# A change to a kernel

A Trainium2 kernel in Tile. Each change is traced through the code before it is run; then its result is given, and at the end why.

## The inputs

From the reference program:

~~~python
kernel_name = 'mk_flamingo_gated_d2_seqx_r4_0fbf85'
~~~

The reference program's inputs, by name, type and shape:

~~~text
x: float32 [4, 512, 256]
ctx_1024: float32 [4, 512, 256]
g_xattn: float32 [2]
g_ffn: float32 [2]
L0_xattn_Wq: float32 [256, 256]
L0_xattn_bq: float32 [256]
L0_xattn_Wk: float32 [256, 256]
L0_xattn_bk: float32 [256]
L0_xattn_Wv: float32 [256, 256]
L0_xattn_bv: float32 [256]
L0_xattn_Wo: float32 [256, 256]
L0_xattn_bo: float32 [256]
L0_ffn_W1: float32 [1024, 256]
L0_ffn_b1: float32 [1024]
L0_ffn_W2: float32 [256, 1024]
L0_ffn_b2: float32 [256]
L1_xattn_Wq: float32 [256, 256]
L1_xattn_Wk: float32 [256, 256]
L1_xattn_Wv: float32 [256, 256]
L1_ffn_W_router: float32 [256, 4]
L1_ffn_W1: float32 [4, 256, 1024]
L1_ffn_b1: float32 [4, 1024]
L1_ffn_Wo: float32 [1024, 256]
L1_ffn_bo: float32 [256]
L1_ffn_ln_gamma: float32 [256]
L1_ffn_ln_beta: float32 [256]
~~~

## The kernel

This version passes the check below. Lines that stand in the diff are not repeated here, as marked.

~~~python
from contextlib import ExitStack
import numpy as np
import concourse.bass as bass
import concourse.tile as tile
from concourse import mybir
from concourse.bass import ts
from concourse.masks import make_identity
from concourse._compat import with_exitstack
F32 = mybir.dt.float32
AF = mybir.ActivationFunctionType
# ... lines 11 to 396 stand in the diff
    i = {name: np.asarray(v) for name, v in inputs.items()}
# ... lines 398 to 417 stand in the diff
                i["L1_ffn_bo"], i["L1_ffn_ln_gamma"], i["L1_ffn_ln_beta"],
            ]
        ),
        "gates": np.concatenate([i["g_xattn"], i["g_ffn"]]),
        "w10": i["L0_ffn_W1"].T,
        "b10": i["L0_ffn_b1"].reshape(NF, P).T,
        "w20": i["L0_ffn_W2"].T,
        "wr": i["L1_ffn_W_router"],
        "w1e": i["L1_ffn_W1"],
        "b1e": i["L1_ffn_b1"],
        "wo1": i["L1_ffn_Wo"],
    }
    nc = _bacc.Bacc("TRN2", target_bir_lowering=False, num_devices=1)
    arrays, aps = {}, {}
    for name, v in a.items():
        arrays[f"in_{name}_dram"] = np.ascontiguousarray(v)
        aps[name] = nc.dram_tensor(f"in_{name}_dram", v.shape, F32, kind="ExternalInput").ap()
    out = nc.dram_tensor("out_dram", (B, S, D), F32, kind="ExternalOutput").ap()
    with tile.TileContext(nc) as tc:
        flamingo_kernel(tc, aps, out)
    r = _run(nc, [arrays], core_ids=[0])
    return r.results[0]["out_dram"]
~~~

## The check

Each version is built for the chip and then run in the instruction-level simulator with its race detector on. The run must end, and the outputs must be finite and agree with the reference within bounds. A version can fail by a data race, a semaphore race, a deadlock, NaN or inf, wrong values, a read of memory that it has not written, or a refusal by the build. The simulator fills memory that was never written with NaN and refuses most reads of bytes that still belong to an earlier tile. Tile gives a tile its slot at its first write; tiles of one tag take their slots in the order in which the code first writes them, while other ready work may be reordered; a deadlock over slots is found when the kernel is built.

## Change 1, to the kernel above

~~~diff
--- before.py
+++ after.py
@@ -11,386 +11,558 @@
 ALU = mybir.AluOpType
 AX = mybir.AxisListType
 PSUM = bass.MemoryType.PSUM
+ET = mybir.EngineType
 P = 128
 B, S, D = 4, 512, 256
 H, DK = 16, 16
 NT = S // P
 NC = D // P
-NG, HG = 4, 4
+HG = 4
 HP = 32
 VW = DK + 1
 FF, NF = 1024, 8
 NE = 4
 SCALE = 1.0 / np.sqrt(DK)
 DECAY = 0.1
-LAG = 3
+AHEAD = 5
+SPARE = (DK, 0)
 @with_exitstack
 def flamingo_kernel(ctx: ExitStack, tc: tile.TileContext, t: dict, out: bass.AP):
     nc = tc.nc
+    ctx.enter_context(
+        tc.manual_schedule(engines={ET.PE, ET.DVE, ET.Activation, ET.Pool})
+    )
     const = ctx.enter_context(tc.tile_pool(name="const", bufs=1))
     wts = ctx.enter_context(tc.tile_pool(name="wts", bufs=1))
-    act = ctx.enter_context(tc.tile_pool(name="act", bufs=2))
     sml = ctx.enter_context(tc.tile_pool(name="sml", bufs=4))
-    ps2 = ctx.enter_context(tc.tile_pool(name="ps2", bufs=3, space=PSUM))
-    ps1 = ctx.enter_context(tc.tile_pool(name="ps1", bufs=2, space=PSUM))
-    def pair_psum(name):
-        return ps2.tile([P, 2, 512], F32, tag="pair", name=name)
+    ps = ctx.enter_context(tc.tile_pool(name="ps", bufs=7, space=PSUM))
+    pso = ctx.enter_context(tc.tile_pool(name="pso", bufs=1, space=PSUM))
     def bank_psum(name):
-        return ps1.tile([P, 512], F32, tag="bank", name=name)
+        return ps.tile([P, 512], F32, tag="bank", name=name)
     x = [const.tile([P, NT, D], F32, tag=f"x{b}", name=f"x{b}") for b in range(B)]
     cT = [const.tile([P, NC, S], F32, tag=f"cT{b}", name=f"cT{b}") for b in range(B)]
     def load_batch(b):
         nc.sync.dma_start(out=x[b], in_=t["x"][b].rearrange("(n p) d -> p n d", p=P))
         nc.scalar.dma_start(out=cT[b], in_=t["ctxT"][b].rearrange("(c p) s -> p c s", p=P))
     def load_attn(layer):
-        wq = wts.tile([P, NC, NG * P], F32, tag="wq", name=f"wq{layer}")
-        wk = wts.tile([P, NC, NG * P], F32, tag="wk", name=f"wk{layer}")
-        wv = wts.tile([P, NC, D], F32, tag="wv", name=f"wv{layer}")
-        for w, src in ((wq, "wq"), (wk, "wk"), (wv, "wv")):
+        got = []
+        for src in ("wq", "wk", "wv"):
+            w = const.tile([P, NC, D], F32, tag=f"{src}{layer}", name=f"{src}{layer}")
             nc.sync.dma_start(out=w, in_=t[f"{src}{layer}"].rearrange("(c p) f -> p c f", p=P))
-        return wq, wk, wv
+            got.append(w)
+        return got
     load_batch(0)
-    attn_w = load_attn(0)
-    wo0 = const.tile([P, NC, D], F32, tag="wo0", name="wo0")
-    nc.scalar.dma_start(out=wo0, in_=t["wo0"].rearrange("(c p) f -> p c f", p=P))
-    qkb = const.tile([P, 3, NG], F32, tag="qkb", name="qkb")
-    nc.scalar.dma_start(out=qkb, in_=t["qkb"].rearrange("r p g -> p r g"))
+    attn_w = [load_attn(0)]
+    qkb = const.tile([P, 2, NC], F32, tag="qkb", name="qkb")
+    nc.scalar.dma_start(out=qkb, in_=t["qkb"].rearrange("r p t -> p r t"))
+    half = const.tile([P, 2], F32, tag="half", name="half")
+    nc.scalar.dma_start(out=half, in_=t["half"])
+    ext = const.tile([P, 2, 2, NT], F32, tag="ext", name="ext")
+    nc.scalar.dma_start(out=ext, in_=t["ext"])
     rows = const.tile([P, 6, D], F32, tag="rows", name="rows")
     nc.scalar.dma_start(out=rows, in_=t["rows"].partition_broadcast(P))
     bv0, bo0, b20, bo1, gam1, bet1 = (rows[:, i, :] for i in range(6))
     gates = const.tile([P, 4], F32, tag="gates", name="gates")
     nc.scalar.dma_start(out=gates, in_=t["gates"].partition_broadcast(P))
+    wo0 = const.tile([P, NC, D], F32, tag="wo0", name="wo0")
+    nc.scalar.dma_start(out=wo0, in_=t["wo0"].rearrange("(c p) f -> p c f", p=P))
     b10 = const.tile([P, NF], F32, tag="b10", name="b10")
     nc.scalar.dma_start(out=b10, in_=t["b10"])
     for b in range(1, B):
         load_batch(b)
-    w1q = wts.tile([P, NC, FF], F32, tag="w1", name="w1q")
+    wff = wts.tile([P, 4 * FF], F32, tag="wff", name="wff")
+    w1q = wff[:, 0 : 2 * FF].rearrange("p (c f) -> p c f", c=NC)
+    w2q = wff[:, 2 * FF : 4 * FF].rearrange("p (c f) -> p c f", c=NF)
     nc.sync.dma_start(out=w1q, in_=t["w10"].rearrange("(c p) f -> p c f", p=P))
-    w2q = wts.tile([P, NF, D], F32, tag="w2", name="w2q")
     nc.sync.dma_start(out=w2q, in_=t["w20"].rearrange("(c p) f -> p c f", p=P))
+    attn_w.append(load_attn(1))
     wr = const.tile([P, NC, NE], F32, tag="wr", name="wr")
     nc.scalar.dma_start(out=wr, in_=t["wr"].rearrange("(c p) e -> p c e", p=P))
     b1e = const.tile([NE, FF], F32, tag="b1e", name="b1e")
     nc.scalar.dma_start(out=b1e, in_=t["b1e"])
+    wo1 = const.tile([P, NF, D], F32, tag="wo1", name="wo1")
+    nc.sync.dma_start(out=wo1, in_=t["wo1"].rearrange("(c p) f -> p c f", p=P))
     ident = const.tile([P, P], F32, tag="ident", name="ident")
     make_identity(nc, ident)
     ones = const.tile([P, P], F32, tag="ones", name="ones")
     nc.gpsimd.memset(ones, 1.0)
-    eps = const.tile([P, 2], F32, tag="eps", name="eps")
-    nc.gpsimd.memset(eps[:, 0:1], 1e-5)
-    nc.gpsimd.memset(eps[:, 1:2], 1e-12)
+    power = const.tile([P, NT], F32, tag="power", name="power")
+    nc.gpsimd.memset(power, -0.5)
     pick = const.tile([NE, NE, P], F32, tag="pick", name="pick")
     for e in range(NE):
         nc.vector.tensor_copy(pick[:, e, :], ident[:NE, e : e + 1].to_broadcast([NE, P]))
     order = const.tile([P, NT, NE], F32, tag="order", name="order")
     for e in range(NE):
         nc.gpsimd.memset(order[:, :, e : e + 1], float(NE - e))
-    dec = const.tile([P, S + (NT - 1) * P], F32, tag="dec", name="dec")
+    tg = const.tile([P, 4], F32, tag="tg", name="tg")
+    nc.scalar.activation(tg, gates, AF.Tanh)
+    gx0, gx1, gf0, gf1 = (tg[:, i : i + 1] for i in range(4))
+    dec = const.tile([P, P], F32, tag="dec", name="dec")
     nc.gpsimd.iota(
-        dec, pattern=[[1, S + (NT - 1) * P]], base=-(NT - 1) * P, channel_multiplier=-1,
-        allow_small_or_imprecise_dtypes=True,
+        dec, pattern=[[1, P]], base=0, channel_multiplier=-1, allow_small_or_imprecise_dtypes=True
     )
     nc.scalar.activation(dec, dec, AF.Abs)
     nc.scalar.activation(dec, dec, AF.Exp, scale=-DECAY)
+    for row, g in ((bo0, gx0), (b20, gf0), (gam1, gf1), (bet1, gf1)):
+        nc.vector.tensor_scalar_mul(row, row, g)
+    att = tc.tile_pool(name="att", bufs=2)
+    act = att.__enter__()
+    kpos = act.tile([P, S], F32, tag="p", name="kpos", bufs=6)
+    nc.gpsimd.iota(
+        kpos, pattern=[[1, S]], base=0, channel_multiplier=0, allow_small_or_imprecise_dtypes=True
+    )
+    bqk = const.tile([P, 2, NC, 2], F32, tag="bqk", name="bqk")
+    for i in range(2):
+        for e in range(2):
+            nc.vector.tensor_scalar_mul(bqk[:, i, :, e], qkb[:, i, :], half[:, e : e + 1])
+    kext = []
+    for tt in range(NC):
+        kext.append([])
+        for e in range(2):
+            kx = act.tile([P, S], F32, tag=f"kx{tt}{e}", name=f"kx{tt}{e}", bufs=1)
+            beta = sml.tile([P, NT], F32, tag="beta", name=f"beta{tt}{e}")
+            nc.vector.tensor_scalar(beta, ext[:, e, 1, :], bqk[:, 1, tt, e : e + 1], None, ALU.add)
+            for kt in range(NT):
+                nc.vector.tensor_scalar(
+                    kx[:, ts(kt, P)], kpos[:, ts(kt, P)], ext[:, e, 0, kt : kt + 1],
+                    beta[:, kt : kt + 1], ALU.mult, ALU.add,
+                )
+            kext[tt].append(kx)
+    kone = const.tile([P, 2], F32, tag="kone", name="kone")
+    nc.gpsimd.memset(kone, 1.0)
+    nc.vector.tensor_tensor(kone, kone, half, ALU.subtract)
     VC = H * VW + HP - VW
     v_sb = []
     for i in range(2):
-        v = const.tile([P, NT, VC + 1], F32, tag=f"v{i}", name=f"v{i}")
+        v = act.tile([P, NT, VC + 1], F32, tag=f"v{i}", name=f"v{i}", bufs=1)
         nc.gpsimd.memset(v, 0.0)
         vh = v[:, :, 0 : H * VW].rearrange("p n (h w) -> p n h w", w=VW)
         for n in range(NT):
             nc.gpsimd.memset(vh[:, n, :, DK : DK + 1], 1.0)
         v_sb.append((v, vh))
+    tok = sml.tile([P, NT], F32, tag="tokpos", name="tokpos", bufs=1)
+    nc.gpsimd.iota(
+        tok, pattern=[[-P, NT]], base=0, channel_multiplier=-1, allow_small_or_imprecise_dtypes=True
+    )
     m_sb = []
-    for i in range(2):
-        m = const.tile([P, NT, HG, HP], F32, tag=f"m{i}", name=f"m{i}")
-        nc.gpsimd.memset(m, 0.0)
-        m_sb.append(m)
-    tg = const.tile([P, 4], F32, tag="tg", name="tg")
-    nc.scalar.activation(tg, gates, AF.Tanh)
-    gx0, gx1, gf0, gf1 = (tg[:, i : i + 1] for i in range(4))
-    for row, g in ((bo0, gx0), (b20, gf0), (gam1, gf1), (bet1, gf1)):
-        nc.vector.tensor_scalar_mul(row, row, g)
-    def quantize(w, name):
-        flat = w.rearrange("p a b -> p (a b)")
+    for layer in range(2):
+        m_sb.append([])
+        for e in range(2):
+            m = act.tile([P, NT, HG, HP], F32, tag=f"m{layer}{e}", name=f"m{layer}{e}", bufs=1)
+            nc.gpsimd.memset(m, 0.0)
+            if layer == 0:
+                for n in range(NT):
+                    r = SPARE[e] + 1 + n
+                    nc.gpsimd.memset(m[:, n, :, r : r + 1], -1.0)
+                    nc.vector.tensor_copy(
+                        m[:, n, :, r + NT : r + NT + 1],
+                        tok[:, n : n + 1].unsqueeze(1).to_broadcast([P, HG, 1]),
+                    )
+            m_sb[layer].append(m)
+    def quantize(flat, name):
+        thr = sml.tile([P, 2], F32, tag="qthr", name=f"qthr_{name}")
         part = sml.tile([P, 1], F32, tag="qpart", name=f"qpart_{name}")
-        nc.vector.tensor_reduce(part, flat, AX.X, ALU.add, apply_absolute_value=True)
-        tot = bank_psum(f"qtot_{name}")
-        nc.tensor.matmul(tot[:, 0:1], lhsT=ones, rhs=part, start=True, stop=True)
-        thr = sml.tile([P, 2], F32, tag="qthr", name=f"qthr_{name}")
-        mean = sml.tile([P, 1], F32, tag="qmean", name=f"qmean_{name}")
-        nc.vector.tensor_scalar(mean, tot[:, 0:1], 1.0 / (D * FF), 1e-5, ALU.mult, ALU.add)
-        nc.vector.tensor_scalar(thr[:, 0:1], mean, 0.5, None, ALU.mult)
-        nc.vector.tensor_scalar(thr[:, 1:2], mean, -0.5, None, ALU.mult)
-        for i in range(4):
-            piece = flat[:, ts(i, 512)]
-            neg = act.tile([P, 512], F32, tag="q2", name=f"neg_{name}{i}")
-            nc.vector.tensor_scalar(neg, piece, thr[:, 1:2], None, ALU.is_lt)
-            nc.vector.scalar_tensor_tensor(piece, piece, thr[:, 0:1], neg, ALU.is_gt, ALU.subtract)
-    def layernorm(src, dst, which, name):
+        def total():
+            nc.vector.tensor_reduce(part, flat, AX.X, ALU.add, apply_absolute_value=True)
+        def limits():
+            tot = bank_psum(f"qtot_{name}")
+            nc.tensor.matmul(tot[:, 0:1], lhsT=ones, rhs=part, start=True, stop=True)
+            mean = sml.tile([P, 1], F32, tag="qmean", name=f"qmean_{name}")
+            nc.vector.tensor_scalar(mean, tot[:, 0:1], 1.0 / (D * FF), 1e-5, ALU.mult, ALU.add)
+            nc.vector.tensor_scalar(thr[:, 0:1], mean, 0.5, None, ALU.mult)
+            nc.vector.tensor_scalar(thr[:, 1:2], mean, -0.5, None, ALU.mult)
+        def piece(i):
+            def run():
+                w = flat[:, ts(i, 512)]
+                neg = act.tile([P, 512], F32, tag="neg", name=f"neg_{name}{i}", bufs=1)
+                nc.vector.tensor_scalar(neg, w, thr[:, 1:2], None, ALU.is_lt)
+                nc.vector.scalar_tensor_tensor(w, w, thr[:, 0:1], neg, ALU.is_gt, ALU.subtract)
+            return run
+        return [total, limits, *(piece(i) for i in range(4))]
+    def layernorm(src, dst, eps, name):
         mv = sml.tile([P, NT, 2], F32, tag="mv", name=f"mv_{name}")
         for n in range(NT):
             st = sml.tile([P, 6], F32, tag="st", name=f"st_{name}{n}")
             nc.vector.bn_stats(st, src[:, n, :])
             nc.vector.bn_aggr(mv[:, n, :], st)
+        var = sml.tile([P, NT], F32, tag="var", name=f"var_{name}")
+        nc.gpsimd.tensor_scalar(var, mv[:, :, 1], eps, None, ALU.add)
         rstd = sml.tile([P, NT], F32, tag="rstd", name=f"rstd_{name}")
-        nc.scalar.activation(rstd, mv[:, :, 1], AF.Sqrt, bias=eps[:, which : which + 1])
-        nc.vector.reciprocal(rstd, rstd)
+        nc.gpsimd.tensor_tensor(rstd, var, power, ALU.pow)
+        fix = sml.tile([P, NT], F32, tag="fix", name=f"fix_{name}")
+        nc.gpsimd.tensor_tensor(fix, rstd, rstd, ALU.mult)
+        nc.gpsimd.tensor_tensor(fix, fix, var, ALU.mult)
+        nc.gpsimd.tensor_scalar(fix, fix, -0.5, 1.5, ALU.mult, ALU.add)
+        nc.gpsimd.tensor_tensor(rstd, rstd, fix, ALU.mult)
         for n in range(NT):
-            nc.vector.tensor_scalar(
+            nc.gpsimd.tensor_scalar(
                 dst[:, n, :], src[:, n, :], mv[:, n, 0:1], rstd[:, n : n + 1], ALU.subtract, ALU.mult
             )
-    def transposed(src, name):
-        dst = act.tile([P, NC, S], F32, tag="xT", name=f"xT_{name}")
-        for c in range(NC):
-            pt = bank_psum(f"pt_{name}{c}")
-            for n in range(NT):
-                nc.tensor.transpose(pt[:, ts(n, P)], src[:, n, ts(c, P)], ident)
-            nc.scalar.copy(dst[:, c, :], pt)
-        return dst
-    def normed(b, name):
-        xn = act.tile([P, NT, D], F32, tag="tok", name=f"xn_{name}", bufs=3)
-        layernorm(x[b], xn, 0, name)
-        return xn, transposed(xn, name)
-    def project_v(layer, b, wv):
-        v, vh = v_sb[b % 2]
-        for n2 in range(NT // 2):
-            pv = pair_psum(f"pv{layer}_{b}{n2}")
-            for i in range(2):
-                n = 2 * n2 + i
-                for c in range(NC):
-                    nc.tensor.matmul(
-                        pv[:, i, :D], lhsT=cT[b][:, c, ts(n, P)], rhs=wv[:, c, :],
-                        start=(c == 0), stop=(c == NC - 1),
-                    )
-                to = vh[:, n, :, 0:DK]
-                of = pv[:, i, :D].rearrange("p (h d) -> p h d", d=DK)
-                if layer == 0:
-                    nc.vector.tensor_tensor(to, of, bv0.rearrange("p (h d) -> p h d", d=DK), ALU.add)
-                else:
-                    nc.vector.tensor_scalar(to, of, 0.0, None, ALU.max)
-        return v
-    def attn_first(layer, b, g, xT, wq, wk):
-        nm = f"{layer}_{b}{g}"
-        pqk = pair_psum(f"pqk{nm}")
-        for i, (w, src) in enumerate(((wq, xT), (wk, cT[b]))):
-            for c in range(NC):
-                nc.tensor.matmul(
-                    pqk[:, i, :], lhsT=w[:, c, ts(g, P)], rhs=src[:, c, :],
-                    start=(c == 0), stop=(c == NC - 1),
-                )
-        q = act.tile([P, S], F32, tag="q", name=f"q{nm}")
-        k = act.tile([P, S], F32, tag="k", name=f"k{nm}")
-        if layer == 0:
-            nc.scalar.activation(q, pqk[:, 0, :], AF.Identity, bias=qkb[:, 0, g : g + 1])
-            nc.scalar.activation(k, pqk[:, 1, :], AF.Identity, bias=qkb[:, 1, g : g + 1])
-        else:
-            nc.scalar.activation(q, pqk[:, 0, :], AF.Relu)
-            nc.scalar.activation(k, pqk[:, 1, :], AF.Relu, bias=qkb[:, 2, g : g + 1])
-        m = m_sb[g % 2]
+    def transposed(src, dst, c, name):
+        pt = bank_psum(f"pt_{name}{c}")
         for n in range(NT):
-            for h2 in range(HG // 2):
-                psc = pair_psum(f"pm{nm}{n}{h2}")
-                for i in range(2):
-                    r = (2 * h2 + i) * HP
-                    nc.tensor.matmul(
-                        psc[:, i, :], lhsT=q[r : r + DK, ts(n, P)], rhs=k[r : r + DK, :],
-                        start=True, stop=True,
-                    )
-                nc.vector.tensor_reduce(m[:, n, 2 * h2 : 2 * h2 + 2, DK], psc, AX.X, ALU.max)
-        pm = bank_psum(f"pmT{nm}")
-        for n in range(NT):
-            nc.tensor.transpose(pm[:, ts(n, P)], m[:, n].rearrange("p h w -> p (h w)"), ident)
-        q2 = act.tile([P, S], F32, tag="q2", name=f"q2{nm}")
-        nc.vector.tensor_tensor(q2, q, pm, ALU.subtract)
-        return q2, k
-    def attn_second(layer, b, g, q2, k, v, o):
-        nm = f"{layer}_{b}{g}"
-        po = bank_psum(f"po{nm}")
-        def weighted(kt, h2, p):
-            for i in range(2):
-                j = 2 * h2 + i
-                c0 = (g * HG + j) * VW
-                nc.tensor.matmul(
-                    po[j * HP : (j + 1) * HP, :], lhsT=v[:, kt, c0 : c0 + HP], rhs=p[:, i, :],
-                    start=(kt == 0), stop=(kt == NT - 1),
-                )
-        behind = []
-        for kt in range(NT):
-            for h2 in range(HG // 2):
-                psc = pair_psum(f"psc{nm}{kt}{h2}")
-                for i in range(2):
-                    r = (2 * h2 + i) * HP
-                    nc.tensor.matmul(
-                        psc[:, i, :], lhsT=k[r : r + VW, ts(kt, P)], rhs=q2[r : r + VW, :],
-                        start=True, stop=True,
-                    )
-                p = act.tile([P, 2, S], F32, tag="p", name=f"p{nm}{kt}{h2}", bufs=5)
-                nc.scalar.activation(p, psc, AF.Exp, scale=SCALE)
-                if layer == 0:
-                    d0 = (NT - 1 - kt) * P
-                    d = dec[:, d0 : d0 + S].unsqueeze(1).to_broadcast([P, 2, S])
-                    eng = nc.gpsimd if h2 == 0 else nc.vector
-                    eng.tensor_tensor(p, p, d, ALU.mult)
-                behind.append((kt, h2, p))
-                if len(behind) > LAG:
-                    weighted(*behind.pop(0))
-        for unit in behind:
-            weighted(*unit)
-        oT = act.tile([P, S], F32, tag="oT", name=f"oT{nm}")
-        nc.scalar.copy(oT, po)
-        pn = bank_psum(f"pn{nm}")
-        for n in range(NT):
-            nc.tensor.transpose(pn[:, ts(n, P)], oT[:, ts(n, P)], ident)
-        pn = pn.rearrange("p (n h w) -> p n h w", h=HG, w=HP)
-        rec = sml.tile([P, NT, HG], F32, tag="rec", name=f"rec{nm}")
-        nc.vector.reciprocal(rec, pn[:, :, :, DK])
-        if layer == 1:
-            nc.vector.tensor_scalar_mul(rec, rec, gx1)
-        ov = o[:, :, g * HG * DK : (g + 1) * HG * DK].rearrange("p n (h d) -> p n h d", d=DK)
-        for n in range(NT):
-            nc.vector.tensor_tensor(
-                ov[:, n], pn[:, n, :, 0:DK], rec[:, n].unsqueeze(2).to_broadcast([P, HG, DK]), ALU.mult
-            )
-    def attn_out(layer, b, o):
-        if layer == 1:
-            nc.gpsimd.tensor_tensor(x[b], x[b], o, ALU.add)
-            return
-        oT = transposed(o, f"o{b}")
-        nc.gpsimd.tensor_tensor(x[b], x[b], bo0.unsqueeze(1).to_broadcast([P, NT, D]), ALU.add)
-        residual(b, oT, NC, wo0, gx0, f"wo{b}")
-    def residual(b, aT, chunks, w, g, name):
-        for n2 in range(NT // 2):
-            py = pair_psum(f"py_{name}{n2}")
-            for i in range(2):
+            nc.tensor.transpose(pt[:, ts(n, P)], src[:, n, ts(c, P)], ident)
+        nc.scalar.copy(dst[:, c, :], pt)
+    def residual(b, n2, aT, chunks, w, g, name):
+        py = []
+        def half_of(i):
+            def run():
+                if i == 0:
+                    py.append(bank_psum(f"py_{name}{n2}").rearrange("p (i d) -> p i d", i=2))
                 n = 2 * n2 + i
                 for c in range(chunks):
                     nc.tensor.matmul(
-                        py[:, i, :D], lhsT=aT[:, c, ts(n, P)], rhs=w[:, c, :],
+                        py[0][:, i, :], lhsT=aT[:, c, ts(n, P)], rhs=w[:, c, :],
                         start=(c == 0), stop=(c == chunks - 1),
                     )
-            xs = x[b][:, 2 * n2 : 2 * n2 + 2, :]
-            nc.vector.scalar_tensor_tensor(xs, py[:, :, :D], g, xs, ALU.mult, ALU.add)
-    def attention(layer, weights, meanwhile=()):
-        wq, wk, wv = weights
-        pending, per_b = None, {}
-        for b in range(B):
-            for other in meanwhile[b : b + 1]:
-                other()
-            xT = normed(b, f"a{layer}_{b}")[1]
-            v = project_v(layer, b, wv)
-            o = act.tile([P, NT, D], F32, tag="tok", name=f"o{layer}_{b}", bufs=3)
-            per_b[b] = (v, o)
-            for g in range(NG):
-                got = attn_first(layer, b, g, xT, wq, wk)
-                if pending is not None:
-                    finish(layer, pending, per_b)
-                pending = (b, g, *got)
-        finish(layer, pending, per_b)
-    def finish(layer, pending, per_b):
-        b, g, q2, k = pending
-        v, o = per_b[b]
-        attn_second(layer, b, g, q2, k, v, o)
-        if g == NG - 1:
-            attn_out(layer, b, o)
+                if i == 1:
+                    xs = x[b][:, 2 * n2 : 2 * n2 + 2, :]
+                    nc.vector.scalar_tensor_tensor(xs, py[0], g, xs, ALU.mult, ALU.add)
+            return run
+        return [half_of(0), half_of(1)]
+    groups = [(layer, b, g // 2, g % 2) for layer in range(2) for b in range(B) for g in range(4)]
+    xTs, qs, ks, q2s, pos, os_ = {}, {}, {}, {}, {}, {}
+    ps_exp = {}
+    def prepare(layer, b):
+        nm = f"a{layer}_{b}"
+        st = {}
+        def norm():
+            st["xn"] = act.tile([P, NT, D], F32, tag="xn", name=f"xn_{nm}", bufs=1)
+            layernorm(x[b], st["xn"], 1e-5, nm)
+        def turn(c):
+            def run():
+                if c == 0:
+                    xTs[layer, b] = act.tile([P, NC, S], F32, tag="xT", name=f"xT_{nm}", bufs=3)
+                transposed(st["xn"], xTs[layer, b], c, nm)
+            return run
+        def values(n2):
+            def run():
+                wv = attn_w[layer][2]
+                vh = v_sb[b % 2][1]
+                pv = bank_psum(f"pv{nm}{n2}").rearrange("p (i d) -> p i d", i=2)
+                for i in range(2):
+                    n = 2 * n2 + i
+                    for c in range(NC):
+                        nc.tensor.matmul(
+                            pv[:, i, :], lhsT=cT[b][:, c, ts(n, P)], rhs=wv[:, c, :],
+                            start=(c == 0), stop=(c == NC - 1),
+                        )
+                for i in range(2):
+                    to = vh[:, 2 * n2 + i, :, 0:DK]
+                    of = pv[:, i, :].rearrange("p (h d) -> p h d", d=DK)
+                    if layer == 0:
+                        nc.vector.tensor_tensor(to, of, bv0.rearrange("p (h d) -> p h d", d=DK), ALU.add)
+                    else:
+                        nc.scalar.activation(to, of, AF.Relu)
+            return run
+        return [norm, turn(0), turn(1), values(0), values(1)]
+    def project(layer, b, tt):
+        nm = f"{layer}_{b}{tt}"
+        wq, wk, _ = attn_w[layer]
+        def product(w, src, name):
+            pp = bank_psum(f"{name}{nm}")
+            for c in range(NC):
+                nc.tensor.matmul(
+                    pp, lhsT=w[:, c, ts(tt, P)], rhs=src[:, c, :], start=(c == 0), stop=(c == NC - 1)
+                )
+            return pp
+        def queries():
+            pq = product(wq, xTs[layer, b], "pq")
+            for e in range(2):
+                q = act.tile([P, S], F32, tag="q", name=f"q{nm}{e}", bufs=4)
+                if layer == 0:
+                    nc.scalar.activation(
+                        q, pq, AF.Identity, bias=bqk[:, 0, tt, e : e + 1], scale=half[:, e : e + 1]
+                    )
+                else:
+                    nc.scalar.activation(q, pq, AF.Relu, scale=half[:, e : e + 1])
+                qs[layer, b, tt, e] = q
+        def keys():
+            pk = product(wk, cT[b], "pk")
+            for e in range(2):
+                k = act.tile([P, S], F32, tag="k", name=f"k{nm}{e}", bufs=5)
+                if layer == 0:
+                    nc.vector.scalar_tensor_tensor(
+                        k, pk, half[:, e : e + 1], kext[tt][e], ALU.mult, ALU.add
+                    )
+                else:
+                    nc.scalar.activation(
+                        k, pk, AF.Relu, bias=kone[:, e : e + 1], scale=half[:, e : e + 1]
+                    )
+                ks[layer, b, tt, e] = k
+        return [queries, keys]
+    def score(out_, lhs, rhs, i, n):
+        r = slice(i * HP, (i + 1) * HP)
+        nc.tensor.matmul(out_, lhsT=lhs[r, ts(n, P)], rhs=rhs[r, :], start=True, stop=True)
+    def maxima(v, i):
+        g = groups[v // NT]
+        n = v % NT
+        pm = bank_psum(f"pm{v}{i}")
+        score(pm, qs[g], ks[g], i, n)
+        m = m_sb[g[0]][g[3]]
+        nc.vector.tensor_reduce(m[:, n, i, SPARE[g[3]] : SPARE[g[3]] + 1], pm, AX.X, ALU.max)
+    def shift(s):
+        g = groups[s]
+        m = m_sb[g[0]][g[3]]
+        pm = bank_psum(f"pmT{s}")
+        for n in range(NT):
+            nc.tensor.transpose(pm[:, ts(n, P)], m[:, n].rearrange("p h w -> p (h w)"), ident)
+        q2 = act.tile([P, S], F32, tag="q2", name=f"q2_{s}", bufs=2)
+        nc.vector.tensor_tensor(q2, qs[g], pm, ALU.subtract)
+        q2s[g] = q2
+    def weights(u, pair):
+        g = groups[u // NT]
+        kt = u % NT
+        p = act.tile([P, 2, S], F32, tag="p", name=f"p{u}{pair}", bufs=6)
+        banks = []
+        for i in range(2):
+            psc = bank_psum(f"psc{u}{pair}{i}")
+            score(psc, ks[g], q2s[g], 2 * pair + i, kt)
+            banks.append(psc)
+        for i in range(2):
+            nc.scalar.activation(p[:, i, :], banks[i], AF.Exp, scale=SCALE)
+        if g[0] == 0:
+            d = p[:, :, ts(kt, P)]
+            nc.gpsimd.tensor_tensor(d, d, dec.unsqueeze(1).to_broadcast([P, 2, P]), ALU.mult)
+        ps_exp[u, pair] = p
+    def weighted(u):
+        layer, b, tt, e = groups[u // NT]
+        kt = u % NT
+        if kt == 0:
+            pos[u // NT] = pso.tile([P, S], F32, tag="po", name=f"po{u // NT}")
+        po = pos[u // NT]
+        for i in range(HG):
+            c0 = (8 * tt + 2 * i + e) * VW
+            nc.tensor.matmul(
+                po[i * HP : (i + 1) * HP, :], lhsT=v_sb[b % 2][0][:, kt, c0 : c0 + HP],
+                rhs=ps_exp[u, i // 2][:, i % 2, :], start=(kt == 0), stop=(kt == NT - 1),
+            )
+    def finish(s):
+        layer, b, tt, e = groups[s]
+        st = {}
+        def keep():
+            st["oT"] = act.tile([P, S], F32, tag="oT", name=f"oT{s}", bufs=2)
+            nc.scalar.copy(st["oT"], pos[s])
+        def divide():
+            pn = bank_psum(f"pn{s}")
+            for n in range(NT):
+                nc.tensor.transpose(pn[:, ts(n, P)], st["oT"][:, ts(n, P)], ident)
+            pn = pn.rearrange("p (n h w) -> p n h w", h=HG, w=HP)
+            rec = sml.tile([P, NT, HG], F32, tag="rec", name=f"rec{s}")
+            nc.vector.reciprocal(rec, pn[:, :, :, DK])
+            if layer == 1:
+                nc.vector.tensor_scalar_mul(rec, rec, gx1)
+            if (tt, e) == (0, 0):
+                os_[layer, b] = act.tile([P, NT, D], F32, tag="o", name=f"o{layer}_{b}", bufs=2)
+            ov = os_[layer, b].rearrange("p n (t i e d) -> p n t i e d", t=NC, i=HG, e=2)
+            nc.vector.tensor_tensor(
+                ov[:, :, tt, :, e, :], pn[:, :, :, 0:DK],
+                rec.unsqueeze(3).to_broadcast([P, NT, HG, DK]), ALU.mult,
+            )
+            if layer == 1 and (tt, e) == (1, 1):
+                nc.gpsimd.tensor_tensor(x[b], x[b], os_[layer, b], ALU.add)
+        return keep, divide
     def ffn0(b):
-        xT = normed(b, f"f0_{b}")[1]
-        nc.gpsimd.tensor_tensor(x[b], x[b], b20.unsqueeze(1).to_broadcast([P, NT, D]), ALU.add)
-        h = act.tile([P, NF, S], F32, tag="big", name=f"h{b}")
-        for f2 in range(NF // 2):
-            ph = pair_psum(f"ph{b}{f2}")
-            for i in range(2):
-                f = 2 * f2 + i
+        st = {}
+        def turn_o(c):
+            def run():
+                if c == 0:
+                    st["oT"] = act.tile([P, NC, S], F32, tag="xT", name=f"oTT{b}", bufs=3)
+                    nc.gpsimd.tensor_tensor(
+                        x[b], x[b], bo0.unsqueeze(1).to_broadcast([P, NT, D]), ALU.add
+                    )
+                transposed(os_[0, b], st["oT"], c, f"o{b}")
+            return run
+        def late(k, n2, *args):
+            def run():
+                if (args[-1], n2) not in st:
+                    st[args[-1], n2] = residual(b, n2, st[args[0]], *args[1:])
+                st[args[-1], n2][k]()
+            return run
+        def norm():
+            st["xn"] = act.tile([P, NT, D], F32, tag="xn", name=f"xn_f0_{b}", bufs=1)
+            layernorm(x[b], st["xn"], 1e-5, f"f0_{b}")
+            nc.gpsimd.tensor_tensor(
+                x[b], x[b], b20.unsqueeze(1).to_broadcast([P, NT, D]), ALU.add
+            )
+        def turn(c):
+            def run():
+                if c == 0:
+                    st["xT"] = act.tile([P, NC, S], F32, tag="xT", name=f"xTf0_{b}", bufs=3)
+                transposed(st["xn"], st["xT"], c, f"f0_{b}")
+            return run
+        def hidden(f):
+            def run():
+                if f == 0:
+                    st["h"] = act.tile([P, NF, S], F32, tag="h", name=f"h{b}", bufs=1)
+                ph = bank_psum(f"ph{b}{f}")
                 for c in range(NC):
                     nc.tensor.matmul(
-                        ph[:, i, :], lhsT=w1q[:, c, ts(f, P)], rhs=xT[:, c, :],
+                        ph, lhsT=w1q[:, c, ts(f, P)], rhs=st["xT"][:, c, :],
                         start=(c == 0), stop=(c == NC - 1),
                     )
-                nc.scalar.activation(h[:, f, :], ph[:, i, :], AF.Relu, bias=b10[:, f : f + 1])
-        residual(b, h, NF, w2q, gf0, f"f0{b}")
-    def ffn1(b, w1e, wo1):
-        xn, xT = normed(b, f"f1_{b}")
-        plg = bank_psum(f"plg{b}")[:, 0 : NT * NE].rearrange("p (n e) -> p n e", e=NE)
-        for n in range(NT):
-            for c in range(NC):
-                nc.tensor.matmul(
-                    plg[:, n, :], lhsT=xT[:, c, ts(n, P)], rhs=wr[:, c, :],
-                    start=(c == 0), stop=(c == NC - 1),
-                )
-        top = sml.tile([P, NT], F32, tag="top", name=f"top{b}")
-        nc.vector.tensor_reduce(top, plg, AX.X, ALU.max)
-        oh = sml.tile([P, NT, NE], F32, tag="oh", name=f"oh{b}")
-        nc.vector.tensor_tensor(oh, plg, top.unsqueeze(2).to_broadcast([P, NT, NE]), ALU.is_ge)
-        nc.vector.tensor_tensor(oh, oh, order, ALU.mult)
-        nc.vector.tensor_reduce(top, oh, AX.X, ALU.max)
-        nc.vector.tensor_tensor(oh, oh, top.unsqueeze(2).to_broadcast([P, NT, NE]), ALU.is_equal)
-        poh = bank_psum(f"poh{b}")
-        for n in range(NT):
-            nc.tensor.transpose(poh[:NE, ts(n, P)], oh[:, n, :], ident)
-        ohT = sml.tile([NE, S], F32, tag="ohT", name=f"ohT{b}", bufs=2)
-        nc.scalar.copy(ohT, poh[:NE, :])
-        xm = act.tile([P, NE, NC, S], F32, tag="big", name=f"xm{b}")
-        for e in range(NE):
-            pe = bank_psum(f"pe{b}{e}")
-            nc.tensor.matmul(pe, lhsT=pick[:, e, :], rhs=ohT, start=True, stop=True)
-            for c in range(NC):
-                nc.vector.tensor_tensor(xm[:, e, c, :], xT[:, c, :], pe, ALU.mult)
-        a = act.tile([P, NF, S], F32, tag="big", name=f"a{b}")
-        for f2 in range(NF // 2):
-            ph = pair_psum(f"pg{b}{f2}")
-            for i in range(2):
-                f = 2 * f2 + i
-                for e in range(NE):
-                    for c in range(NC):
-                        nc.tensor.matmul(
-                            ph[:, i, :], lhsT=w1e[:, e, c, ts(f, P)], rhs=xm[:, e, c, :],
-                            start=(e == 0 and c == 0), stop=False,
-                        )
-                nc.tensor.matmul(ph[:, i, :], lhsT=b1e[:, ts(f, P)], rhs=ohT, start=False, stop=True)
-            nc.scalar.activation(a[:, 2 * f2 : 2 * f2 + 2, :], ph, AF.Gelu)
-        nc.gpsimd.tensor_tensor(xn, xn, bo1.unsqueeze(1).to_broadcast([P, NT, D]), ALU.add)
-        y = act.tile([P, NT, D], F32, tag="tok", name=f"y{b}", bufs=3)
+                nc.scalar.activation(st["h"][:, f, :], ph, AF.Relu, bias=b10[:, f : f + 1])
+            return run
+        nothing = lambda: None
+        return [
+            turn_o(0), turn_o(1),
+            *(late(k, n2, "oT", NC, wo0, gx0, f"wo{b}") for n2 in range(2) for k in range(2)),
+            norm, nothing, nothing, nothing,
+            turn(0), turn(1),
+            *(hidden(f) for f in range(NF)),
+            *(late(k, n2, "h", NF, w2q, gf0, f"f0{b}") for n2 in range(2) for k in range(2)),
+        ]
+    n_units = len(groups) * NT
+    places: dict[tuple[int, int], list] = {}
+    def place(jobs, first, last):
+        for k, job in enumerate(jobs):
+            at = int(2 * (first + (k + 0.5) * (last - first) / len(jobs)))
+            places.setdefault((at // 2, at % 2), []).append(job)
+    for s in range(len(groups)):
+        places.setdefault((NT * s - 1, 0), []).append(lambda s=s: shift(s))
+        keep, divide = finish(s)
+        places.setdefault((NT * s + NT, 0), []).append(keep)
+        places.setdefault((NT * s + NT + 1, 0), []).append(divide)
+    for layer in range(2):
+        for b in range(B):
+            first = 4 * NT * (B * layer + b)
+            if first:
+                norm, *rest = prepare(layer, b)
+                place([norm], first - 15, first - 14)
+                place(rest, first - 12, first - 9)
+                place(project(layer, b, 0), first - 8, first - 6)
+            place(project(layer, b, 1), first, first + 2)
+    place(quantize(wff[:, 0 : 2 * FF], "w1"), 4, 10)
+    place(quantize(wff[:, 2 * FF : 4 * FF], "w2"), 10, 16)
+    for b, (first, last) in enumerate(((18, 42), (42, 62), (62, 80), (80, 96))):
+        place(ffn0(b), first, last)
+    for job in prepare(0, 0) + project(0, 0, 0):
+        job()
+    for u in range(-AHEAD, n_units + 2):
+        v = u + AHEAD
+        for pair in range(2):
+            if v < n_units:
+                maxima(v, 2 * pair)
+                maxima(v, 2 * pair + 1)
+            if 0 <= u < n_units:
+                weights(u, 1 - pair)
+            if pair == 0 and 1 <= u <= n_units:
+                weighted(u - 1)
+            for job in places.pop((u, pair), ()):
+                job()
+    assert not places, sorted(places)
+    att.__exit__(None, None, None)
+    act = ctx.enter_context(tc.tile_pool(name="moe", bufs=2))
+    w1e = act.tile([P, NE, NC, FF], F32, tag="w1e", name="w1e", bufs=1)
+    for e in range(NE):
+        nc.sync.dma_start(out=w1e[:, e], in_=t["w1e"][e].rearrange("(c p) f -> p c f", p=P))
+    def route(b):
+        st = {}
+        def norm():
+            st["xn"] = act.tile([P, NT, D], F32, tag="xn", name=f"xn_f1_{b}")
+            layernorm(x[b], st["xn"], 1e-5, f"f1_{b}")
+            nc.gpsimd.tensor_tensor(
+                x[b], x[b], bet1.unsqueeze(1).to_broadcast([P, NT, D]), ALU.add
+            )
+        def turn(c):
+            def run():
+                if c == 0:
+                    st["xT"] = act.tile([P, NC, S], F32, tag="xT", name=f"xTf1_{b}")
+                transposed(st["xn"], st["xT"], c, f"f1_{b}")
+            return run
+        def logits():
+            plg = bank_psum(f"plg{b}")[:, 0 : NT * NE].rearrange("p (n e) -> p n e", e=NE)
+            for n in range(NT):
+                for c in range(NC):
+                    nc.tensor.matmul(
+                        plg[:, n, :], lhsT=st["xT"][:, c, ts(n, P)], rhs=wr[:, c, :],
+                        start=(c == 0), stop=(c == NC - 1),
+                    )
+            top = sml.tile([P, NT], F32, tag="top", name=f"top{b}")
+            nc.vector.tensor_reduce(top, plg, AX.X, ALU.max)
+            oh = sml.tile([P, NT, NE], F32, tag="oh", name=f"oh{b}")
+            nc.vector.tensor_tensor(oh, plg, top.unsqueeze(2).to_broadcast([P, NT, NE]), ALU.is_ge)
+            nc.vector.tensor_tensor(oh, oh, order, ALU.mult)
+            nc.vector.tensor_reduce(top, oh, AX.X, ALU.max)
+            nc.vector.tensor_tensor(oh, oh, top.unsqueeze(2).to_broadcast([P, NT, NE]), ALU.is_equal)
+            st["oh"] = oh
+        def turn_oh():
+            poh = bank_psum(f"poh{b}")
+            for n in range(NT):
+                nc.tensor.transpose(poh[:NE, ts(n, P)], st["oh"][:, n, :], ident)
+            st["ohT"] = sml.tile([NE, S], F32, tag="ohT", name=f"ohT{b}", bufs=2)
+            nc.scalar.copy(st["ohT"], poh[:NE, :])
+        def masked(e):
+            def run():
+                if e == 0:
+                    st["xm"] = act.tile([P, NE, NC, S], F32, tag="xm", name=f"xm{b}")
+                pe = bank_psum(f"pe{b}{e}")
+                nc.tensor.matmul(pe, lhsT=pick[:, e, :], rhs=st["ohT"], start=True, stop=True)
+                for c in range(NC):
+                    nc.vector.tensor_tensor(st["xm"][:, e, c, :], st["xT"][:, c, :], pe, ALU.mult)
+                if e == 0:
+                    nc.gpsimd.tensor_tensor(
+                        st["xn"], st["xn"], bo1.unsqueeze(1).to_broadcast([P, NT, D]), ALU.add
+                    )
+            return run
+        return st, [norm, turn(0), turn(1), logits, turn_oh, *(masked(e) for e in range(NE))]
+    def experts(b, st, meanwhile):
+        meanwhile = list(meanwhile)
+        def other():
+            if meanwhile:
+                meanwhile.pop(0)()
+        a = act.tile([P, NF, S], F32, tag="a", name=f"a{b}", bufs=1)
+        other()
+        for f in range(NF):
+            ph = bank_psum(f"pg{b}{f}")
+            for e in range(NE):
+                for c in range(NC):
+                    nc.tensor.matmul(
+                        ph, lhsT=w1e[:, e, c, ts(f, P)], rhs=st["xm"][:, e, c, :],
+                        start=(e == 0 and c == 0), stop=False,
+                    )
+            nc.tensor.matmul(ph, lhsT=b1e[:, ts(f, P)], rhs=st["ohT"], start=False, stop=True)
+            nc.scalar.activation(a[:, f, :], ph, AF.Gelu)
+            other()
+        y = act.tile([P, NT, D], F32, tag="y", name=f"y{b}")
         for n2 in range(NT // 2):
-            py = pair_psum(f"pyf1_{b}{n2}")
+            py = bank_psum(f"pyf1_{b}{n2}").rearrange("p (i d) -> p i d", i=2)
             for i in range(2):
                 n = 2 * n2 + i
                 for f in range(NF):
                     nc.tensor.matmul(
-                        py[:, i, :D], lhsT=a[:, f, ts(n, P)], rhs=wo1[:, f, :],
+                        py[:, i, :], lhsT=a[:, f, ts(n, P)], rhs=wo1[:, f, :],
                         start=(f == 0), stop=(f == NF - 1),
                     )
             sl = slice(2 * n2, 2 * n2 + 2)
-            nc.vector.tensor_tensor(y[:, sl, :], py[:, :, :D], xn[:, sl, :], ALU.add)
-        layernorm(y, y, 1, f"y{b}")
-        nc.gpsimd.tensor_tensor(x[b], x[b], bet1.unsqueeze(1).to_broadcast([P, NT, D]), ALU.add)
-        nc.gpsimd.tensor_tensor(y, y, gam1.unsqueeze(1).to_broadcast([P, NT, D]), ALU.mult)
-        nc.vector.tensor_tensor(y, y, x[b], ALU.add)
-        nc.sync.dma_start(out=out[b].rearrange("(n p) d -> p n d", p=P), in_=y)
-    attention(
-        0, attn_w,
-        (lambda: None, lambda: quantize(w1q, "w1"), lambda: quantize(w2q, "w2")),
-    )
-    attn_w = load_attn(1)
+            nc.vector.tensor_tensor(y[:, sl, :], py, st["xn"][:, sl, :], ALU.add)
+            other()
+        layernorm(y, y, 1e-12, f"y{b}")
+        for n in range(NT):
+            nc.vector.tensor_tensor(y[:, n, :], y[:, n, :], gam1, ALU.mult)
+            nc.vector.tensor_tensor(y[:, n, :], y[:, n, :], x[b][:, n, :], ALU.add)
+            nc.sync.dma_start(out=out[b, ts(n, P), :], in_=y[:, n, :])
+    st, jobs = route(0)
+    for job in jobs:
+        job()
     for b in range(B):
-        ffn0(b)
-    w1e = wts.tile([P, NE, NC, FF], F32, tag="w1", name="w1e")
-    for e in range(NE):
-        nc.sync.dma_start(out=w1e[:, e], in_=t["w1e"][e].rearrange("(c p) f -> p c f", p=P))
-    wo1 = wts.tile([P, NF, D], F32, tag="w2", name="wo1")
-    nc.sync.dma_start(out=wo1, in_=t["wo1"].rearrange("(c p) f -> p c f", p=P))
-    attention(1, attn_w)
-    for b in range(B):
-        ffn1(b, w1e, wo1)
-def _padded_cols(w):
-    o = np.zeros((D, H, HP), w.dtype)
-    o[:, :, :DK] = w.reshape(D, H, DK)
-    return o.reshape(D, H * HP)
-def _padded_bias(b, spare):
-    o = np.zeros((NG, HG, HP), np.float32)
-    o[:, :, DK] = spare
-    if b is not None:
-        o[:, :, :DK] = b.reshape(NG, HG, DK)
-    return o.reshape(NG, P).T
+        following = route(b + 1) if b + 1 < B else (None, [])
+        experts(b, st, following[1])
+        st = following[0]
+def _extra_rows():
+    o = np.zeros((HG, HP, 2, 2, NT), np.float32)
+    for e in range(2):
+        o[:, SPARE[e], e, 1, :] = 1.0
+        for n in range(NT):
+            for kt in range(NT):
+                o[:, SPARE[e] + 1 + n, e, 0, kt] = DECAY / SCALE * np.sign(n - kt)
+                o[:, SPARE[e] + 1 + NT + n, e, 1, kt] = -DECAY / SCALE * np.sign(n - kt)
+    return o.reshape(P, 2, 2, NT)
+def _halves():
+    o = np.zeros((HG, 2, DK, 2), np.float32)
+    for e in range(2):
+        o[:, e, :, e] = 1.0
+    return o.reshape(P, 2)
 def kernel(**inputs):
     import concourse.bacc as _bacc
     from concourse.bass_utils import run_bass_kernel_spmd as _run
@@ -398,20 +570,18 @@
     a = {
         "x": i["x"],
         "ctxT": i["ctx_1024"].transpose(0, 2, 1),
-        "wq0": _padded_cols(i["L0_xattn_Wq"].T),
-        "wk0": _padded_cols(i["L0_xattn_Wk"].T),
+        "wq0": i["L0_xattn_Wq"].T,
+        "wk0": i["L0_xattn_Wk"].T,
         "wv0": i["L0_xattn_Wv"].T,
         "wo0": i["L0_xattn_Wo"].T,
-        "wq1": _padded_cols(i["L1_xattn_Wq"].T),
-        "wk1": _padded_cols(i["L1_xattn_Wk"].T),
+        "wq1": i["L1_xattn_Wq"].T,
+        "wk1": i["L1_xattn_Wk"].T,
         "wv1": i["L1_xattn_Wv"].T,
         "qkb": np.stack(
-            [
-                _padded_bias(i["L0_xattn_bq"], 0.0),
-                _padded_bias(i["L0_xattn_bk"], 1.0),
-                _padded_bias(None, 1.0),
-            ]
+            [i["L0_xattn_bq"].reshape(NC, P).T, i["L0_xattn_bk"].reshape(NC, P).T]
         ),
+        "half": _halves(),
+        "ext": _extra_rows(),
         "rows": np.stack(
             [
                 i["L0_xattn_bv"], i["L0_xattn_bo"], i["L0_ffn_b2"],
~~~

### Trace

1. Hunks in order.
 - Constants: `LAG` goes; `AHEAD = 5` and `SPARE` arrive.
 - `tc.manual_schedule` takes PE, DVE, Activation and Pool.
 - PSUM becomes tag `bank` (7) plus `po` (1).
 - Weights go to `const`; `wff` holds both ffn0 matrices.
 - Pool `att` holds p(6), kx, v, m, neg(1), xn(1), xT(3), q(4), k(5), q2(2), oT(2), o(2), h(1).
 - `layernorm` moves to Pool with `ALU.pow`.
 - Attention becomes a loop over units, and other work is inserted through `places`.
 - The last FFN uses pool `moe`.
 - Host packing changes to `_halves` and `_extra_rows`.

2. PSUM space. Each `bank` tile is 512 fp32, one 2 KiB bank; 7 + 1 = 8 banks. The Trainium skill's PSUM page gives 8 per partition, so it fits exactly.

3. SBUF space, bytes per partition.
 - `const`: x 16384, cT 16384, six attention weights 12288, rows 6144, wo0 2048, b1e 4096, wo1 8192, ident and ones 1024, pick 2048, dec 512, small tiles padded to 32 B 416. That is 69536. `wff` adds 16384, giving 85920.
 - `sml`: ten 32 B tags of four slots 1280, rec and oh 512, tokpos 32, ohT 4096. That is 5920.
 - `att`: p 24576, kx 8192, v 2 × 4608 = 9216, m 8192, neg 2048, xn 4096, xT 12288, q 8192, k 10240, q2 4096, oT 4096, o 8192, h 16384. That is 119808.
 - Total 211648. The skill's SBUF page gives about 208 KiB, so about 1,200 are left. `moe` sums to 106496, less than `att`. Space closes.

4. Does the decay algebra hold? `dec` covers only the diagonal block. For other blocks `_extra_rows` puts `DECAY / SCALE * sign(n - kt)` times key position against the m column -1, and the opposite sign against m column -(token position). `q2 = q - pm` gives +1 and +position at the spare rows. For n > kt the exponent term is DECAY·(key − query), negative as needed. The block-index rows select n because `m[:, n, :, r]` is nonzero only in its own n. The maxima come from `q`, whose spare rows are zero, so they omit the decay; the shift cancels in the division by column DK. Values close.

5. Is a row that `q2` reads unwritten? `memset(m, 0.0)` covers the whole m tile, and `q` is written on all 128 partitions by the activation with scale `half`. Closed.

6. Could the `bank` ring lock up? `half_of(0)` holds `py` until `half_of(1)`, up to one unit later, while a unit writes eight banks. Slots come from a free pool, so the other six circulate; `maxima` and `weights` hold one or two until a consumer that stands immediately after. No cycle arises over the `bank` slots.

7. Tag `xn` has one slot and two users, `prepare` and `ffn0`. Their lifetimes need placing. `place` uses `at = int(2 * (first + (k + 0.5) * (last - first) / len(jobs)))`. An ffn0 list has 2 + 4 + 4 + 2 + 8 + 4 = 24 jobs: norm is k = 6, turn(0) k = 10, turn(1) k = 11.
 - `ffn0(0)`, 18 to 42, step 1: norm 24.5, turn(1) 29.5. `prepare` with first = 32 holds xn from 17.5 to 21.1, and with first = 48 from 33.5 to 37.1. Disjoint.
 - `ffn0(1)`, 42 to 62, step 0.8333: norm 47.42, slot (47, 0); turn(0) 50.75, slot (50, 1); turn(1) 51.58, slot (51, 1).
 - `prepare(1, 0)`, first = 64: `place([norm], 49, 50)` gives int(99), slot (49, 1).
 So `xn_a1_0` is first written in code order at (49, 1), while `xn_f0_1` is still to be read at (50, 1) and (51, 1).

8. Is that a mere delay or a cycle? The first write of `xn_a1_0` is `nc.gpsimd.tensor_scalar(dst[:, n, :], ...)` on Pool. It waits for the only slot, hence for PE's transposes of `turn(1)` at (51, 1). Pool is named in `manual_schedule`, so later Pool work stands behind it.
 - Unit 50 lies in layer 0: 50 // 4 = 12, groups[12] = (0, 3, 0, 0). `weights(50, pair)` therefore issues `nc.gpsimd.tensor_tensor(d, d, dec..., ALU.mult)` after the blocked write.
 - In iteration u = 51, pair 0, `weighted(50)` runs on PE with `rhs=ps_exp[50, ...]`; its diagonal block comes from those Pool multiplies.
 - `turn(1)` is popped at (51, 1), after `weighted(50)` on PE, which is also held in program order.
 Pool waits for PE's turn(1); PE's turn(1) stands behind weighted(50); weighted(50) waits for Pool's multiply; that multiply stands behind the blocked write. The cycle is closed.

9. Could another slot open it? `bufs=1` appears in both allocations of tag `xn`, and both are in pool `act`, which is still `att` while the loop runs. The three `nothing` entries only widen the gap between norm and turn. No line moves the Pool multiplies ahead.

10. The later overlaps. `ffn0(2)` has its norm at 66.875, while `prepare(1, 1)` holds xn from 65.5 to 69.1. Here units 64 and up are layer 1, where `if g[0] == 0` skips the Pool multiply, so PE can reach its transposes. `ffn0(3)`, norm at 84.33 against 81.5 to 85.1, is alike. These are delays; only the meeting at unit 49 has the Pool link back to PE.

11. Remaining places. Pool's `pow`, `mult` and `add` read SBUF only, so the rule that GpSimd cannot touch PSUM is kept. `quantize` finishes `wff` by unit 16 and `hidden` first reads it after unit 30. `w1e` reuses `att` bytes after their releases.

12. Weighing: arithmetic, space and operand placement hold. The single `xn` slot at units 49 to 51 makes a wait cycle between Pool and PE on every schedule that keeps the listed engines in program order, which is what `manual_schedule` is taken to mean; its definition is not printed. The forecast is a deadlock over slots, expected at build.

Verdict before the run: it deadlocks (chance of passing: 10 in 100).

### Result

The version deadlocked.

~~~text
DeadlockException: Deadlock detected!
Tile xn_a1_0_2674 (needed by I-2697, InstTensorScalarPtr from kernel.py::198) is waiting for a slot of tag 'xn' of pool 'att' (bufs=1); all of that tag's slots are held by xn_f0_1_2543.
If the tiles on a line above must be live at the same time, raise bufs= for their tag or give some of them another tag.
  line 606, in kernel: with tile.TileContext(nc) as tc:
~~~

## Trying a fix

Step 8 found this: the one `xn` slot of pool `att` is held by `xn_f0_1` when `xn_a1_0` needs it at slot (49, 1). The repair must place both turns of `ffn0(1)` before that write; with every other buffer kept, a second 4096-byte buffer does not fit, since only about 1,200 bytes remain.

~~~diff
--- before.py
+++ after.py
@@ -435,5 +435,5 @@
     place(quantize(wff[:, 0 : 2 * FF], "w1"), 4, 10)
     place(quantize(wff[:, 2 * FF : 4 * FF], "w2"), 10, 16)
-    for b, (first, last) in enumerate(((18, 42), (42, 62), (62, 80), (80, 96))):
+    for b, (first, last) in enumerate(((18, 42), (42, 57), (62, 80), (80, 96))):
         place(ffn0(b), first, last)
     for job in prepare(0, 0) + project(0, 0, 0):
~~~

The step becomes 0.625: norm lands at (46, 0), turn(0) at (48, 1) and turn(1) at (49, 0), ahead of the prepare write at (49, 1). `xT` still has at most three live tiles, `h` one, and space is unchanged. The later `xn` overlaps in layer 1 lack the Pool multiply and should only wait. A denser window or numerics that have not yet been run could expose another fault, but a pass is likelier. Chance of passing: 76 in 100.

The patched version passed the check.

The run confirms that the earlier placement cures the fault for the check; the patched version was not run on a chip. No access is switched off. It gives up spread: the 24 jobs of `ffn0(1)` fill 15 units, not 20, and none lies from 57 to 62. "The repair must place both turns" is too strong: by the code order, putting only the norm of `prepare(1, 0)` at slot (52, 0), behind turn(1) of `ffn0(1)` at (51, 1) and ahead of its own turn(0), would also break the cycle; this was not run. The same shift for every batch would not do: the norm of `prepare(1, 1)` would land at (68, 0), behind the norm of `ffn0(2)` at (66, 1), and its own turn(0) on PE would stand ahead of the turns of `ffn0(2)` that free the slot. The windows of `ffn0(2)` and `ffn0(3)` still overlap `prepare` on `xn`.

## Why change 1 failed

The deciding rule is one slot per live tile: a first write waits for the holder's last read, and that read may not depend on work behind the write. The slot count comes from `bufs=1`; that the named engines keep code order is inferred from `manual_schedule`, whose definition is not printed. Before the change, the normed tiles used tag `tok` with `bufs=3`, and no manual schedule was set.

On a chip. The build stops while the instructions are being ordered, so no program exists and nothing reaches a chip.

The trace in hindsight. The forecast before the first run was right. Step 8 decided it, on the slots computed in step 7. The message confirms the waiting tile, the holder and the blocked instruction's kind, but not the links of the cycle behind them.

The recount gives the same 24 jobs, the same slots and the same total of 211648 bytes. The in-order part of step 8 still rests on the unseen definition of `manual_schedule`, as step 12 says.

Step 10's claim is now run: the patched version keeps one `xn` slot and the overlaps of `ffn0(2)` and `ffn0(3)`, and it does not deadlock. Its pass also supports the closings on space, on values and on the `bank` ring.

To carry over. When interleaved jobs share a one-slot tag and the engines are scheduled by hand, compute each job's place and check that the holder's last read precedes the next first write in code order; where it does not, follow what stands behind the blocked write to see whether that last read depends on it.
